# Moving the attention-output evacuation and the transposed-attention copy from the Vector engine to the Scalar engine, with a steadier row-max schedule

A Trainium2 kernel in raw Bass, reviewed for correctness before it was run.

## The reference

~~~python
import numpy as np
import jax
import jax.numpy as jnp
def _softmax(x, axis=-1):
    return jax.nn.softmax(x, axis=axis)
def _gelu(x):
    return jax.nn.gelu(x, approximate=True)
def _silu(x):
    return jax.nn.silu(x)
def _sigmoid(x):
    return jax.nn.sigmoid(x)
def _layernorm(x, axis=-1, eps=1e-05):
    m = jnp.mean(x, axis=axis, keepdims=True)
    v = jnp.var(x, axis=axis, keepdims=True)
    return (x - m) / jnp.sqrt(v + eps)
def _scatter_add(tgt, idx, src, axis=0):
    return tgt.at[idx].add(src)
def _segment_sum(src, seg, n):
    return jax.ops.segment_sum(src, seg, n)
kernel_name = 'mk_hybrid_d1_jaxref_r8_6378d1'
def setup_inputs(seed: int=0):
    np.random.seed(seed)
    _w = jnp.asarray
    def _L0_attn_a_setup():
        import jax, jax.numpy as jnp
        import numpy as np
        HDC_DIM = 512
        N_HEADS = 4
        HEAD_DIM = HDC_DIM // N_HEADS
        def _ste_sign(w):
            alpha = jnp.mean(jnp.abs(w), axis=-1, keepdims=True)
            hard = alpha * jnp.sign(w)
            hard = jnp.where(hard == 0, alpha, hard)
            return jax.lax.stop_gradient(hard - w) + w
        key = jax.random.key(seed)
        kx, kq, kk, kv = jax.random.split(key, 4)
        B, T = (4, 256)
        x = jax.random.normal(kx, (B, T, HDC_DIM), dtype=jnp.float32)
        bv_q = jax.random.normal(kq, (N_HEADS, HEAD_DIM), dtype=jnp.float32) * 0.02
        bv_k = jax.random.normal(kk, (N_HEADS, HEAD_DIM), dtype=jnp.float32) * 0.02
        bv_v = jax.random.normal(kv, (N_HEADS, HEAD_DIM), dtype=jnp.float32) * 0.02
        return {'x': x, 'bv_q': bv_q, 'bv_k': bv_k, 'bv_v': bv_v}
    _L0_attn_a_in = _L0_attn_a_setup()
    def _L0_attn_b_setup():
        import math
        import jax, jax.numpy as jnp
        import numpy as np
        NUM_HEADS = 32
        HIDDEN = 512
        HEAD_DIM = HIDDEN // NUM_HEADS
        NEG_INF = -1e+30
        def _alibi_slopes(n: int) -> jnp.ndarray:
            cp2 = 2 ** math.floor(math.log2(n))
            base = 2.0 ** (-2.0 ** (-(math.log2(cp2) - 3)))
            slopes = base ** np.arange(1, cp2 + 1, dtype=np.float64)
            if cp2 != n:
                extra_base = 2.0 ** (-2.0 ** (-(math.log2(2 * cp2) - 3)))
                rem = min(cp2, n - cp2)
                extra = extra_base ** np.arange(1, 1 + 2 * rem, 2, dtype=np.float64)
                slopes = np.concatenate([slopes, extra])
            return jnp.asarray(slopes, dtype=jnp.float32)
        key = jax.random.key(seed)
        k1, k2, k3 = jax.random.split(key, 3)
        B, S = (2, 256)
        hidden_states = jax.random.normal(k1, (B, S, HIDDEN), dtype=jnp.float32)
        Wqkv = jax.random.normal(k2, (HIDDEN, NUM_HEADS * HEAD_DIM + 2 * HEAD_DIM), dtype=jnp.float32) * 0.02
        Wo = jax.random.normal(k3, (HIDDEN, HIDDEN), dtype=jnp.float32) * 0.02
        return {'hidden_states': hidden_states, 'Wqkv': Wqkv, 'Wo': Wo}
    _L0_attn_b_in = _L0_attn_b_setup()
    def _L0_ffn_setup():
        import jax, jax.numpy as jnp
        import numpy as np
        @jax.custom_vjp
        def ste_sign(w):
            return jnp.sign(w)
        def _ste_fwd(w):
            return (jnp.sign(w), w)
        def _ste_bwd(w, g):
            mask = ((w > -1) & (w < 1)).astype(g.dtype)
            return (g * mask,)
        ste_sign.defvjp(_ste_fwd, _ste_bwd)
        key = jax.random.key(seed)
        k = jax.random.split(key, 6)
        B, S, H, O, E = (4, 256, 512, 512, 8)
        return {'x': jax.random.normal(k[0], (B, S, H), dtype=jnp.float32), 'weight': jax.random.normal(k[1], (O, H), dtype=jnp.float32) * 0.02, 'bias': jax.random.normal(k[2], (O,), dtype=jnp.float32) * 0.02, 'gate_w': jax.random.normal(k[3], (E, H), dtype=jnp.float32) * 0.02, 'in_channel_scale': jax.random.normal(k[4], (E, H), dtype=jnp.float32), 'out_channel_scale': jax.random.normal(k[5], (E, O), dtype=jnp.float32)}
    _L0_ffn_in = _L0_ffn_setup()
    _d = {'L0_attn_a_x': _L0_attn_a_in['x'], 'L0_attn_a_bv_q': _L0_attn_a_in['bv_q'], 'L0_attn_a_bv_k': _L0_attn_a_in['bv_k'], 'L0_attn_a_bv_v': _L0_attn_a_in['bv_v'], 'L0_attn_b_Wqkv': _L0_attn_b_in['Wqkv'], 'L0_attn_b_Wo': _L0_attn_b_in['Wo'], 'L0_ffn_weight': _L0_ffn_in['weight'], 'L0_ffn_bias': _L0_ffn_in['bias'], 'L0_ffn_gate_w': _L0_ffn_in['gate_w'], 'L0_ffn_in_channel_scale': _L0_ffn_in['in_channel_scale'], 'L0_ffn_out_channel_scale': _L0_ffn_in['out_channel_scale']}
    _x0 = _d['L0_attn_a_x']
    _d['L0_attn_a_x'] = jax.random.normal(jax.random.fold_in(jax.random.key(seed), 1), (2, 1024, 512), dtype=_x0.dtype)
    del _x0
    return _d
def reference(L0_attn_a_x, L0_attn_a_bv_q, L0_attn_a_bv_k, L0_attn_a_bv_v, L0_attn_b_Wqkv, L0_attn_b_Wo, L0_ffn_weight, L0_ffn_bias, L0_ffn_gate_w, L0_ffn_in_channel_scale, L0_ffn_out_channel_scale):
    def _L0_attn_a_ref(x, bv_q, bv_k, bv_v):
        import jax, jax.numpy as jnp
        import numpy as np
        HDC_DIM = 512
        N_HEADS = 4
        HEAD_DIM = HDC_DIM // N_HEADS
        def _ste_sign(w):
            alpha = jnp.mean(jnp.abs(w), axis=-1, keepdims=True)
            hard = alpha * jnp.sign(w)
            hard = jnp.where(hard == 0, alpha, hard)
            return jax.lax.stop_gradient(hard - w) + w
        B, T, D = x.shape
        H, HD = (N_HEADS, HEAD_DIM)
        scale = HD ** (-0.5)
        q_bind = _ste_sign(bv_q)
        k_bind = _ste_sign(bv_k)
        v_bind = _ste_sign(bv_v)
        xh = x.reshape(B, T, H, HD)
        Q = xh * q_bind
        K = xh * k_bind
        V = xh * v_bind
        scores = jnp.einsum('bthd,bshd->bhts', Q, K) * scale
        causal = jnp.tril(jnp.ones((T, T), dtype=bool))
        attn = jnp.where(causal, jax.nn.sigmoid(scores * 4.0), 0.0)
        out = jnp.einsum('bhts,bshd->bthd', attn, V)
        return out.reshape(B, T, D)
    def _L0_attn_b_ref(hidden_states, Wqkv, Wo):
        import math
        import jax, jax.numpy as jnp
        import numpy as np
        NUM_HEADS = 32
        HIDDEN = 512
        HEAD_DIM = HIDDEN // NUM_HEADS
        NEG_INF = -1e+30
        def _alibi_slopes(n: int) -> jnp.ndarray:
            cp2 = 2 ** math.floor(math.log2(n))
            base = 2.0 ** (-2.0 ** (-(math.log2(cp2) - 3)))
            slopes = base ** np.arange(1, cp2 + 1, dtype=np.float64)
            if cp2 != n:
                extra_base = 2.0 ** (-2.0 ** (-(math.log2(2 * cp2) - 3)))
                rem = min(cp2, n - cp2)
                extra = extra_base ** np.arange(1, 1 + 2 * rem, 2, dtype=np.float64)
                slopes = np.concatenate([slopes, extra])
            return jnp.asarray(slopes, dtype=jnp.float32)
        B, S, H = hidden_states.shape
        nH, d = (NUM_HEADS, HEAD_DIM)
        scale = d ** (-0.5)
        qkv = hidden_states @ Wqkv
        q = qkv[..., :nH * d].reshape(B, S, nH, d)
        k = qkv[..., nH * d:nH * d + d]
        v = qkv[..., nH * d + d:]
        scores = jnp.einsum('bqhd,bkd->bhqk', q, k) * scale
        pos_q = jnp.arange(S)[:, None]
        pos_k = jnp.arange(S)[None, :]
        slopes = _alibi_slopes(nH)
        alibi = slopes[:, None, None] * (pos_k - pos_q).astype(jnp.float32)
        causal = pos_k <= pos_q
        scores = jnp.where(causal[None, None], scores + alibi[None], NEG_INF)
        probs = jax.nn.softmax(scores, axis=-1)
        attn = jnp.einsum('bhqk,bkd->bqhd', probs, v).reshape(B, S, H)
        return attn @ Wo
    def _L0_ffn_ref(x, weight, bias, gate_w, in_channel_scale, out_channel_scale):
        import jax, jax.numpy as jnp
        import numpy as np
        @jax.custom_vjp
        def ste_sign(w):
            return jnp.sign(w)
        def _ste_fwd(w):
            return (jnp.sign(w), w)
        def _ste_bwd(w, g):
            mask = ((w > -1) & (w < 1)).astype(g.dtype)
            return (g * mask,)
        ste_sign.defvjp(_ste_fwd, _ste_bwd)
        B, S, H = x.shape
        xf = x.reshape(-1, H)
        router_logits = xf @ gate_w.T
        routing = jax.nn.softmax(router_logits.astype(jnp.float32), axis=1).astype(x.dtype)
        in_scale = routing @ in_channel_scale
        out_scale = routing @ out_channel_scale
        wb = ste_sign(weight)
        out = xf * in_scale @ wb.T * out_scale + bias
        return out.reshape(B, S, -1)
    x = L0_attn_a_x
    x = x + _L0_attn_a_ref(_layernorm(x, axis=-1), L0_attn_a_bv_q, L0_attn_a_bv_k, L0_attn_a_bv_v)
    x = x + _L0_ffn_ref(_layernorm(x, axis=-1), L0_ffn_weight, L0_ffn_bias, L0_ffn_gate_w, L0_ffn_in_channel_scale, L0_ffn_out_channel_scale)
    x = x + _L0_attn_b_ref(_layernorm(x, axis=-1), L0_attn_b_Wqkv, L0_attn_b_Wo)
    x = x + _L0_ffn_ref(_layernorm(x, axis=-1), L0_ffn_weight, L0_ffn_bias, L0_ffn_gate_w, L0_ffn_in_channel_scale, L0_ffn_out_channel_scale)
    return x
_drawn_inputs = setup_inputs
def setup_inputs(seed=0):
    import zlib
    import numpy as np
    out = dict(_drawn_inputs(seed))
    spreads = {}
    factors = {'L0_attn_a_bv_q': 24.415,
     'L0_attn_a_bv_k': 23.875,
     'L0_attn_b_Wqkv': 3.28,
     'L0_attn_b_Wo': 3.368,
     'L0_ffn_bias': 7.441}
    for name, (base, spread) in spreads.items():
        noise = np.random.default_rng([zlib.crc32(name.encode()), seed]).standard_normal(out[name].shape)
        drawn = base * np.exp(spread * noise) if base else spread * noise
        out[name] = jnp.asarray(drawn.astype(out[name].dtype))
    for name, factor in factors.items():
        out[name] = (out[name] * factor).astype(out[name].dtype)
    return out
~~~

## The kernel before

This version passed the check below.

Parts that the change does not touch are left out, as marked.

~~~python
from contextlib import ExitStack
import numpy as np
import concourse.bass as bass
import concourse.mybir as mybir
F32 = mybir.dt.float32
F32R = mybir.dt.float32r
BF16 = mybir.dt.bfloat16
ALU = mybir.AluOpType
ACT = mybir.ActivationFunctionType
AX = mybir.AxisListType
B, T, D = 2, 1024, 512
P = 128
NT = T // P
KT = D // P
CH = 512
NC = T // CH
TPC = CH // P
HA = 4
HB, DH = 32, 16
HP = P // 2
G = HB // 2
GQ = 4
QR = 32
E = 8
EPS = 1e-5
NEG = -1e30
R_SLOPE, R_OFF, R_MAX = 3 * DH, 3 * DH + 2, 3 * DH + 4
R_VALUE = R_SLOPE
NFIX = HP - R_SLOPE
NQS = 3
RS = 64
NPAIR = 3
NPB = 6
WORK = 2 * HA * T + 4 * TPC * CH + KT * CH
NKST = sum(2 * P * (a + 1) for a in range(NT // 2))
LEAD = 4
RATE_PERIOD = 4
MAX_RATE = 3
MOVE_BEHIND = 4
FIRST = 0
TAIL_AT = 52
KEYS_AT = 3
GROUP_ORDER = ("exp", "max", "pv", "exp", "max")
LAG = 2
def plan():
    units, events, count = [], [], {"act": 0, "dve": 0}
    def unit(who, kind, *args):
        count[who] += 1
        units.append(dict(kind=kind, args=args, who=who, order=count[who], k=len(units), slot=len(units) % NPAIR))
        events.append(("unit", units[-1]))
    def step(kind, *args):
        events.append((kind,) + args)
    def norm(b, l, c, stats=TPC):
        for t in range(TPC * (c + 1) - stats, TPC * (c + 1)):
            step("stats", b, l, t)
        step("norm", b, l, c)
    def turn(b, l, c):
        for t in range(TPC * c, TPC * (c + 1), 2):
            unit("act", "turn", b, l, t)
    def outs(b, f, *tiles):
        for t in tiles:
            unit("dve", "out", b, f, t)
            if f == 1 and t % 2 == 1:
                step("store", b, t - 1)
    def head(b):
        norm(b, 0, 0)
        turn(b, 0, 0)
        step("qT", b, 0)
    def sigs(b, m):
        for i in range(0, TPC * (m // HA + 1), 2):
            unit("act", "sig", b, m, i)
    def attn_a(b, first, last, *between):
        between = list(between)
        for m in range(first, last):
            c = m // HA
            for i in range(0, TPC * (c + 1), 2):
                unit("act", "sig", b, m, i)
                if between:
                    between.pop(0)()
            if m >= 1:
                step("weigh", b, m - 1)
    head(0)
    step("va", 0, 0)
    attn_a(0, 0, 1)
    norm(0, 0, 1)
    step("va", 0, 1)
    attn_a(0, 1, 2)
    unit("dve", "small", 0)
    step("channel_scales")
    step("sign")
    for b in range(B):
        if b == 0:
            attn_a(b, 2, 3)
            attn_a(b, 3, HA)
        else:
            step("weigh", b, 2)
            norm(b, 0, 1)
            step("va", b, 1)
        turn(b, 0, 1)
        step("qT", b, 1)
        if b == 0:
            unit("dve", "wT", 0, 0)
            unit("dve", "wT", 0, 1)
            step("halves")
        attn_a(b, HA, HA + 1)
        norm(b, 1, 0)
        attn_a(b, HA + 1, HA + 2)
        turn(b, 1, 0)
        unit("dve", "logits", b, 0, 0)
        attn_a(b, HA + 2, HA + 3, lambda: step("soft", b, 0, 0), lambda: unit("act", "rT", b, 0, 0),
               lambda: unit("dve", "ins", b, 0, 0, 0), lambda: unit("dve", "ins", b, 0, 0, 1))
        attn_a(b, HA + 3, NC * HA, *[lambda t=t: outs(b, 0, t) for t in range(TPC)])
        norm(b, 2, 0)
        step("weigh", b, NC * HA - 1)
        norm(b, 1, 1)
        turn(b, 2, 0)
        unit("dve", "q", b, 0, 0)
        turn(b, 1, 1)
        unit("dve", "logits", b, 0, 1)
        unit("dve", "q", b, 0, 1)
        step("soft", b, 0, 1)
        unit("act", "rT", b, 0, 1)
        unit("dve", "ins", b, 0, 1, 0)
        unit("dve", "ins", b, 0, 1, 1)
        unit("dve", "q", b, 0, 2)
        unit("dve", "q", b, 0, 3)
        step("stack", b, 0)
        step("stack", b, 1)
        outs(b, 0, *range(TPC, NT))
        norm(b, 2, 1)
        unit("act", "k", b, 0)
        unit("act", "v", b, 0)
        first, rest = softmax_events()
        def softmax(e):
            if e[0] == "unit":
                unit("act" if e[1] == "exp" else "dve", e[1], b, *e[2:])
                if e[1] == "mt" and e[2] == 1:
                    step("stack", b, 2)
                if e[1] == "mt" and e[2] == MOVE_BEHIND:
                    step("stack", b, 3)
            else:
                step(e[0], b, *e[1:])
        def some(n):
            for e in first[:n]:
                softmax(e)
            del first[:n]
        turn(b, 2, 1)
        for k in range(KT):
            unit("dve", "q", b, 1, k)
            some(FIRST)
        unit("act", "k", b, 1)
        some(FIRST)
        unit("act", "v", b, 1)
        some(len(first))
        tail = [lambda: norm(b, 3, 0), lambda: turn(b, 3, 0), lambda: unit("dve", "logits", b, 1, 0),
                lambda: step("soft", b, 1, 0), lambda: step("stats", b, 3, TPC),
                lambda: unit("act", "rT", b, 1, 0),
                lambda: unit("dve", "ins", b, 1, 0, 0), lambda: unit("dve", "ins", b, 1, 0, 1),
                lambda: outs(b, 1, 0), lambda: outs(b, 1, 1),
                lambda: step("stats", b, 3, TPC + 1), lambda: outs(b, 1, 2), lambda: outs(b, 1, 3)]
        if b + 1 < B:
            tail += [lambda: None, lambda: norm(b + 1, 0, 0), lambda: None,
                     lambda: turn(b + 1, 0, 0), lambda: step("qT", b + 1, 0)]
        group = 0
        for e in rest:
            softmax(e)
            if e[0] == "pv":
                group += 1
                if group > TAIL_AT and tail:
                    tail.pop(0)()
            if e == ("unit", "ot", NT - 1, 1) and b + 1 < B:
                assert not tail
                step("va", b + 1, 0)
                attn_a(b + 1, 0, 1)
        assert not tail
        norm(b, 3, 1, TPC - 2)
        if b + 1 < B:
            attn_a(b + 1, 1, 2)
        turn(b, 3, 1)
        unit("dve", "logits", b, 1, 1)
        step("soft", b, 1, 1)
        if b + 1 < B:
            sigs(b + 1, 2)
        unit("act", "rT", b, 1, 1)
        unit("dve", "ins", b, 1, 1, 0)
        unit("dve", "ins", b, 1, 1, 1)
        if b + 1 < B:
            step("weigh", b + 1, 1)
            sigs(b + 1, 3)
        outs(b, 1, *range(TPC, NT))
    return units, events
def softmax_events():
    groups = [(qt, half, kt) for qt in range(NT) for half in range(2) for kt in range(qt + 1)]
    extra = [[] for _ in groups]
    at, room_left = len(groups), 0
    first = []
    for qt in reversed(range(NT)):
        start = qt * (qt + 1) - LEAD
        if at > start:
            at, room_left = start, MAX_RATE
        us = [("mt", qt)] + [("max", qt, c, g) for c in reversed(range(qt // TPC + 1)) for g in reversed(range(G))]
        for u in us:
            if room_left == 0:
                at, room_left = at - 1, MAX_RATE - (at % RATE_PERIOD == 0)
            (extra[at] if at >= 0 else first).insert(0, ("unit",) + u)
            if u[0] == "max":
                room_left -= 1
    ev = []
    waiting = []
    for n, (qt, half, kt) in enumerate(groups):
        ahead = extra[n]
        waiting.append((qt, half, kt))
        exps = [("unit", "exp", qt, half, kt, gp) for gp in range(2)]
        for what in GROUP_ORDER:
            if what == "exp":
                ev.append(exps.pop(0))
            elif what == "max" and ahead:
                ev.append(ahead.pop(0))
            elif what == "pv" and len(waiting) > LAG:
                q2, h2, k2 = waiting.pop(0)
                ev.append(("pv", q2, h2, k2))
                ev += after(q2, h2, k2)
        ev += ahead
    for q2, h2, k2 in waiting:
        ev.append(("pv", q2, h2, k2))
        ev += after(q2, h2, k2)
    return first, put_off(ev)
def after(qt, half, kt):
    if kt < qt:
        return []
    return [("late", 1, ("unit", "ot", qt, half))] + ([("late", 2, ("unit", "tt", qt)), ("late", 3, ("unit", "wo", qt))] if half == 1 else [])
def put_off(ev):
    out, late = [], []
    for e in ev:
# ... lines 235 to 237 left out
        out.append(e)
        if e[0] == "pv":
            for x in late:
                x[0] -= 1
# ... lines 242 to 244 left out
def build(nc, x_in, bv_q, bv_k, bv_v, wqkv_in, wo_in, w_in, bias_in, gate_in, ics_in, ocs_in, cq_in, ramp_in, out):
    units, events = plan()
    with ExitStack() as ctx:
        def sb(name, shape, dt=F32):
            return ctx.enter_context(nc.sbuf_tensor(name, shape, dt))
        def psum(name, shape, dt=F32):
            return ctx.enter_context(nc.psum_tensor(name, shape, dt))
        def sem(name):
            return ctx.enter_context(nc.semaphore(name))
# ... lines 254 to 257 left out
        with nc.sbuf_tensor("xn", [P, NT, D], F32) as xn:
            pass
        qT_hi = sb("qT_hi", [P, NC, KT, CH], F32R)
        with nc.sbuf_tensor("work", [P, WORK], F32) as work:
            pass
        with nc.sbuf_tensor("before_early", [P, WORK - KT * CH], F32):
            with nc.sbuf_tensor("q_early", [P, KT, CH], F32R) as q_early:
# ... lines 265 to 268 left out
        with nc.sbuf_tensor("signs", [P, 2, KT, D], F32) as signs:
# ... lines 270 to 273 left out
        wk = sb("wk", [P, KT, 2, HP])
        wo = sb("wo", [P, KT, D])
        wT = sb("wT", [P, KT, D], F32R)
        narrow = sb("narrow", [P, T + 2 * D], F32R)
        rT = narrow[0:RS, 0:T]
        scales = narrow[0:RS, T:T + 2 * D].rearrange("r (a n) -> r a n", a=2)
        gateT = sb("gateT", [P, KT, E])
# ... lines 281 to 312 left out
        NQS_WORDS = G * 2 * P
        assert NQS_WORDS == HA * T == 2 * TPC * CH
        def area(at, *shape):
            n = int(np.prod(shape))
            names = "abcd"[:len(shape)]
# ... lines 318 to 421 left out
        PV_PER = sum(2 * (q + 1) for q in range(NT))
        MASKS = TPC
        def pv_index(b, qt, half, kt):
            return b * PV_PER + qt * (qt + 1) + half * (qt + 1) + kt
        def diag_widths(c, i):
            return max(i * P - c * CH, 0)
        @block.sync
        def _(eng):
            xv = x_in.rearrange("b (t p) d -> b p t d", p=P)
            ov = out.rearrange("b (t p) d -> b p t d", p=P)
            def move_stack(b, a):
                if b == 0 and a == 0:
                    eng.wait_ge(cq_ready, 1)
                eng.wait_ge(*took_at(unit_of["q", b, a // 2, KT - 1]))
                if a >= NQS:
                    eng.wait_ge(filled, last_exp(b, 2 * (a - NQS) + 1)["k"] + 1)
                for j in range(2):
                    r = j * HP + R_SLOPE
                    for i in range(2):
                        at = (2 * i + j) * NFIX
                        eng.dma_start(qs_words[r:r + NFIX, a % NQS, :, i * P:(i + 1) * P],
                                      cq[at:at + NFIX, :, :].bitcast(F32)).then_inc(stack_moved[a], 16)
                lo = a % 2 * 2 * P
                for hh in range(8):
# ... lines 446 to 474 left out
        def _(eng):
# ... lines 476 to 516 left out
            def stage_a_values(b, c):
                eng.wait_ge(setup_out, 2)
                if b > 0 and c == 0:
                    eng.wait_ge(pv_done, b * PV_PER)
                for t in range(TPC * c, TPC * (c + 1)):
                    eng.wait_ge(xn_ready, normed(b, 0, t))
# ... lines 523 to 543 left out
            for e in events:
# ... lines 545 to 550 left out
                elif e[0] == "halves":
                    eng.wait_ge(*took_at(unit_of["wT", 0, 1]))
                    eng.wait_ge(aw_masked, MASKS * HA)
                    eng.memset(kst_all[HP:P, 0, :].bitcast(F32), 0.0).then_inc(halves_zeroed, 1)
                    eng.wait_ge(halves_zeroed, 1)
                    eng.memset(kst_all[0:HP, 1, :].bitcast(F32), 0.0).then_inc(halves_zeroed, 1)
                    eng.wait_ge(halves_zeroed, 2)
                elif e[0] == "unit" and e[1]["kind"] == "sig":
                    mask(e[1])
                elif e[0] == "unit" and e[1]["kind"] == "k":
                    stack_keys(*e[1]["args"])
        @block.scalar
        def _(eng):
# ... lines 564 to 575 left out
                for half in range(2):
                    w = wqkv[:, kt, 0:HB * DH].rearrange("p (m h n) -> p m h n", m=KT, h=2)
                    eng.dma_start(w[:, :, half, :],
                                  wqkv_in[kt * P:(kt + 1) * P, half * D // 2:(half + 1) * D // 2]
                                  .rearrange("p (m n) -> p m n", m=KT)).then_inc(big_loaded, 16)
            eng.dma_start(wqkv[:, :, HB * DH:], wqkv_in.rearrange("(k p) n -> p k n", p=P)[:, :, HB * DH:]
                          ).then_inc(big_loaded, 16)
            eng.dma_start(wo[:, :, :], wo_in.rearrange("(k p) n -> p k n", p=P)).then_inc(big_loaded, 16)
            eng.dma_start(ramp[:, :], ramp_in).then_inc(big_loaded, 16)
            for e in events:
                if e[0] == "sign":
                    eng.wait_ge(w_in_sem, 16)
                    eng.activation(wsg, wraw, ACT.Sign).then_inc(sign_ready, 1)
                if e[0] == "soft":
                    _, b, f, c = e
                    mine = slice(TPC * c, TPC * (c + 1))
                    eng.wait_ge(*took_at(unit_of["logits", b, f, c]))
                    eng.activation(lexp[:, mine, :], lsub[:, mine, :], ACT.Exp).then_inc(exp_ready, 1)
                if e[0] != "unit":
                    continue
                u = e[1]
                kind, args, bank = u["kind"], u["args"], pair[u["slot"]]
                if kind in ("turn", "sig", "rT", "out", "q", "k", "v", "exp"):
                    eng.wait_ge(filled, u["k"] + 1)
                if kind == "turn":
                    _, l, t = args
                    at = t % TPC * P
                    eng.activation(norm_T(l, t // TPC)[:, :, at:at + 2 * P], bank[:, :, :].rearrange("p a (b q) -> p (a b) q", b=2),
                                   ACT.Copy).then_inc(act_took, 1)
                elif kind == "sig":
                    b, m, i = args
                    c = m // HA
                    if m >= 2 and i == 0:
                        eng.wait_ge(av_done, b * HA * NC + m - 1)
                    if i + 1 < TPC * c:
                        eng.activation(aw[m % 2][:, i:i + 2, :], bank[:, :, :], ACT.Sigmoid).then_inc(act_took, 1)
                    else:
                        w0, w1 = diag_widths(c, i), diag_widths(c, i + 1)
                        eng.activation(aw[m % 2][:, i, w0:CH], bank[:, 0, w0:CH], ACT.Sigmoid)
                        eng.activation(aw[m % 2][:, i + 1, w1:CH], bank[:, 1, w1:CH], ACT.Sigmoid).then_inc(act_took, 1)
                elif kind == "rT":
                    c = args[2]
                    eng.activation(rT[:, c * CH:(c + 1) * CH], bank[0:RS, 0, :], ACT.Copy).then_inc(act_took, 1)
                elif kind == "ins":
                    b, f, c, kp = args
                    eng.wait_ge(*took_at(u))
                    if c >= 1 and kp == 0:
                        eng.wait_ge(filled, unit_of["out", b, f, TPC * c - 1]["k"] + 1)
                    eng.activation(h_hi[:, 2 * kp:2 * kp + 2, :], hf[c][:, kp, :, :], ACT.Copy).then_inc(hi_ready, 1)
                elif kind == "out":
                    b, f, t = args
                    if t % TPC >= 2:
                        eng.wait_ge(xf_added, tile_index(b, f, t - 2) + 1)
                    eng.activation(osb[f][t // TPC][:, t % 2, :], bank[:, 1, :], ACT.Copy).then_inc(os_ready, 1)
                elif kind == "q":
                    b, c, k = args
                    eng.activation(qT_hi[:, c, k, :], bank[:, 0, :], ACT.Copy).then_inc(qT_split, 1)
                elif kind == "k":
                    b, c = args
                    if c > 0:
                        eng.wait_ge(filled, unit_of["v", b, c - 1]["k"] + 1)
                        eng.wait_ge(keys_step, 5 * (b * NC + c - 1) + 1)
                    eng.activation(kv, bank[:, 0, :], ACT.Copy).then_inc(act_took, 1)
                elif kind == "v":
                    b, c = args
                    eng.activation(vb[:, TPC * c:TPC * (c + 1), 0:DH],
                                   bank[:, 0, :].rearrange("p (t d) -> p t d", d=P)[:, :, R_VALUE:R_VALUE + DH],
                                   ACT.Copy).then_inc(act_took, 1)
                elif kind == "exp":
                    b, n = args[0], exp_index[u["k"]]
                    if n == KEYS_AT:
                        eng.wait_ge(kst_ready, (b + 1) * NT)
                    if n in (NPB - 2, NPB - 1):
                        eng.wait_ge(stack_moved[0], 16 * 28 * (b + 1))
                        eng.wait_ge(stack_moved[1], 16 * 28 * (b + 1))
                    if n >= NPB:
                        _, qt, half, kt, _ = exp_list[b][n - NPB]["args"]
                        eng.wait_ge(pv_done, pv_index(b, qt, half, kt) + 1)
                    eng.activation(pb[:, n % NPB, :, :], bank[:, :, :], ACT.Exp).then_inc(act_took, 1)
        @block.tensor
        def _(eng):
            def room(u):
                if u["k"] >= NPAIR:
                    eng.wait_ge(*took_at(units[u["k"] - NPAIR]))
            eng.wait_ge(const_ready, 11)
            eng.wait_ge(bind_step, 7)
            eng.transpose(aux[0][:, 0:HA], qks[:, :], ident[0:HA, 0:HA]).then_inc(setup_pe, 1)
            for h in range(HA):
                mm = eng.matmul(aux[1][:, h * P:(h + 1) * P], sel[:, h, :], bnd[:, 2, :], start=True, stop=True)
            mm.then_inc(setup_pe, 1)
            def weigh(b, m):
                c, h = divmod(m, HA)
                n = b * HA * NC + m
                eng.wait_ge(*took_at(unit_of["sig", b, m, TPC * (c + 1) - 2]))
                eng.wait_ge(aw_masked, MASKS * (n + 1))
                eng.wait_ge(va_ready, NT * b + TPC * (c + 1))
                if m >= 2:
                    eng.wait_ge(xa_added, n - 1)
                elif b > 0:
                    eng.wait_ge(ot_ready, 2 * NT * b)
                for t in range(TPC * c, TPC * c + TPC):
                    lo = (t - TPC * c) * P
                    for i in range(t + 1):
                        mm = eng.matmul(aux[n % 2][:, lo:lo + P], aw[m % 2][:, i, lo:lo + P],
                                        va[:, i, h * P:(h + 1) * P], start=(i == 0), stop=(i == t))
                mm.then_inc(av_done, 1)
            def pv(b, qt, half, kt):
                if kt == 0 and qt * 2 + half >= 2:
                    eng.wait_ge(ot_ready, (b * NT + qt) * 2 + half - 1)
                for gp in range(2):
                    u = unit_of["exp", b, qt, half, kt, gp]
                    eng.wait_ge(*took_at(u))
                    for i in range(2):
                        j = 2 * gp + i
                        mm = eng.matmul(aux[half][j * QR:(j + 1) * QR, :], vb[:, kt, :],
                                        pb[:, exp_index[u["k"]] % NPB, i, :], start=(kt == 0), stop=(kt == qt),
                                        tile_position=(0, j * QR))
                mm.then_inc(pv_done, 1)
            for e in events:
                if e[0] == "weigh":
                    weigh(*e[1:])
                if e[0] == "pv":
                    pv(*e[1:])
                if e[0] != "unit":
                    continue
# ... lines 701 to 703 left out
                room(u)
                if kind == "small":
                    eng.wait_ge(small_loaded, 32)
                    eng.matmul(bank[:, 0, :], ones1[:, :], bias1[:, :], start=True, stop=True)
                    for kt in range(KT):
                        mm = eng.transpose(bank[:, 1, kt * E:(kt + 1) * E], gate[:, kt * P:(kt + 1) * P],
                                           ident[0:E, 0:E])
                elif kind == "wT":
                    _, kp = args
                    eng.wait_ge(sign_ready, 1)
                    for kt in (2 * kp, 2 * kp + 1):
                        for o in range(KT):
                            mm = eng.transpose(bank[:, kt % 2, o * P:(o + 1) * P], wsg[:, o, kt * P:(kt + 1) * P],
                                               ident[:, :])
                elif kind == "turn":
                    _, l, t0 = args
                    for t in (t0, t0 + 1):
# ... lines 721 to 745 left out
                elif kind == "ins":
                    _, f, c, kp = args
                    eng.wait_ge(*took_at(unit_of["rT", b, f, c]))
                    for i in range(2):
                        k = 2 * kp + i
# ... lines 751 to 772 left out
                elif kind == "v":
                    _, c = args
                    eng.wait_ge(*took_at(unit_of["k", b, c]))
                    for t in range(TPC):
                        mm = eng.transpose(bank[:, 0, t * P:(t + 1) * P], kv[:, t * P:(t + 1) * P], ident[:, :])
# ... lines 778 to 797 left out
                elif kind == "exp":
                    _, qt, half, kt, gp = args
                    g = (2 * half + gp) * GQ
                    eng.wait_ge(max_moved[qt % 2], 16 * 4 * ((b * NT + qt) // 2 + 1))
                    eng.wait_ge(*took_at(unit_of["v", b, NC - 1]))
                    for i in range(2):
                        mm = eng.matmul(bank[:, i, :], kst[qt // 2][:, i, kt * P:(kt + 1) * P],
# ... lines 805 to 811 left out
                elif kind == "ot":
                    _, qt, half = args
                    eng.wait_ge(ot_ready, (b * NT + qt) * 2 + half + 1)
                    for g in range(GQ):
                        mm = eng.transpose(bank[:, 0, g * P:(g + 1) * P], otS[:, half, g * P:(g + 1) * P], ident[:, :])
                elif kind == "tt":
                    _, qt = args
                    eng.wait_ge(*took_at(unit_of["ot", b, qt, 1]))
                    for kt in range(KT):
                        mm = eng.transpose(bank[:, 0, kt * P:(kt + 1) * P], att[:, kt * P:(kt + 1) * P], ident[:, :])
                elif kind == "wo":
                    _, qt = args
                    eng.wait_ge(*took_at(unit_of["tt", b, qt]))
                    for kt in range(KT):
                        mm = eng.matmul(bank[:, 0, :], attT[:, kt * P:(kt + 1) * P], wo[:, kt, :],
                                        start=(kt == 0), stop=(kt == KT - 1))
                mm.then_inc(filled, 1)
        @block.vector
        def _(eng):
# ... lines 831 to 846 left out
            eng.wait_ge(setup_pe, 1)
            eng.tensor_copy(wqk[:, :], aux[0][:, 0:HA]).then_inc(setup_out, 1)
            eng.wait_ge(setup_pe, 2)
            eng.tensor_copy(vbc[:, :], aux[1][:, :]).then_inc(setup_out, 1)
            eng.wait_ge(const_ready, 11)
            eng.tensor_reduce(key_scale[:, 1:2], ident[:, R_VALUE:HP], AX.X, ALU.add).then_inc(key_scale_step, 1)
# ... lines 853 to 865 left out
            def tile_ready(b, l, t):
# ... lines 867 to 870 left out
                elif l == 2:
                    eng.wait_ge(xf_added, tile_index(b, 0, t) + 1)
                else:
                    eng.wait_ge(*took_at(unit_of["wo", b, t]))
            def norm(b, l, c):
                n = norm_order[b, l, c]
# ... lines 877 to 909 left out
            for e in events:
# ... lines 911 to 916 left out
                elif e[0] == "norm":
                    norm(*e[1:])
                elif e[0] == "qT":
                    _, b, c = e
                    eng.wait_ge(*turned(b, 0, TPC * c + TPC - 1))
                    for h in range(HA):
                        eng.tensor_scalar(qT[:, h, c * CH:(c + 1) * CH], xnT[:, h, c * CH:(c + 1) * CH],
                                          wqk[:, h:h + 1], None, ALU.mult).then_inc(qT_ready, 1)
                elif e[0] == "weigh":
                    _, b, m = e
                    c, h = divmod(m, HA)
                    n = b * HA * NC + m
                    xs = x[:, TPC * c:TPC * c + TPC, h * P:(h + 1) * P]
                    eng.wait_ge(av_done, n + 1)
                    eng.tensor_tensor(xs, aux[n % 2][:, :].rearrange("p (t q) -> p t q", q=P), xs, ALU.add
                                      ).then_inc(xa_added, 1)
                elif e[0] == "soft":
                    route(*e[1:])
                elif e[0] == "pv":
                    _, b, qt, half, kt = e
                    if kt == qt:
                        eng.wait_ge(pv_done, pv_index(b, qt, half, kt) + 1)
                        if qt > 0:
                            eng.wait_ge(filled, unit_of["ot", b, qt - 1, half]["k"] + 1)
                        eng.tensor_copy(otS[:, half, :], aux[half][:, :]).then_inc(ot_ready, 1)
                if e[0] != "unit":
                    continue
                u = e[1]
                kind, args, bank = u["kind"], u["args"], pair[u["slot"]]
                b = args[0]
                if kind in ("small", "wT", "logits", "ins", "max", "mt", "ot", "tt", "wo"):
                    eng.wait_ge(filled, u["k"] + 1)
                if kind == "small":
                    eng.tensor_copy(bias_bc[:, :], bank[:, 0, :]).then_inc(bias_copied, 1)
                    eng.tensor_copy(gateT[:, :, :], bank[:, 1, 0:KT * E].rearrange("p (k e) -> p k e", e=E)
                                    ).then_inc(dve_took, 1)
                elif kind == "wT":
                    _, kp = args
                    eng.tensor_copy(wT[:, 2 * kp:2 * kp + 2, :], bank[:, :, :]).then_inc(dve_took, 1)
                elif kind == "logits":
                    _, f, c = args
                    mine = slice(TPC * c, TPC * (c + 1))
                    lg = bank[:, 0, 0:TPC * E].rearrange("p (t e) -> p t e", e=E)
                    eng.tensor_reduce(lmax[:, mine], lg, AX.X, ALU.max).then_inc(soft_step, 1)
                    eng.wait_ge(soft_step, 6 * ffn_index(b, f, c) + 1)
                    eng.tensor_tensor(lsub[:, mine, :], lg, lmax[:, mine].unsqueeze(2).to_broadcast([P, TPC, E]),
                                      ALU.subtract).then_inc(dve_took, 1)
                elif kind == "ins":
                    _, f, c, kp = args
                    if f == 1 and c == 0 and kp == 0:
                        for a in range(NT // 2):
                            eng.wait_ge(stack_moved[a], 16 * 28 * (b + 1))
                    eng.tensor_tensor(hf[c][:, kp, :, :], bank[:, :, :],
                                      norm_T(2 * f + 1, c)[:, 2 * kp:2 * kp + 2, :], ALU.mult).then_inc(dve_took, 1)
                    eng.wait_ge(hi_ready, 2 * ffn_index(b, f, c) + kp + 1)
                    eng.tensor_tensor(h_lo[:, 2 * kp:2 * kp + 2, :], hf[c][:, kp, :, :],
                                      h_hi[:, 2 * kp:2 * kp + 2, :].bitcast(F32), ALU.subtract).then_inc(lo_ready, 1)
                elif kind == "out":
# ... lines 975 to 977 left out
                    eng.wait_ge(os_ready, n + 1)
                    eng.tensor_tensor(o, bank[:, 0, :], o, ALU.mult).then_inc(dve_took, 1)
                    eng.wait_ge(*took_at(u))
                    eng.wait_ge(biased, n + 1)
                    eng.tensor_tensor(x[:, t, :], o, x[:, t, :], ALU.add).then_inc(xf_added, 1)
                elif kind == "q":
                    _, c, k = args
                    eng.wait_ge(qT_split, (b * NC + c) * KT + k + 1)
                    eng.tensor_tensor(qT_lo[c][:, k, :], bank[:, 0, :], qT_hi[:, c, k, :].bitcast(F32), ALU.subtract
                                      ).then_inc(dve_took, 1)
                elif kind == "k":
                    _, c = args
# ... lines 990 to 994 left out
                    for n, r in enumerate((QR, HP + QR)):
                        eng.tensor_copy(kst[-1][r:r + DH, n, cols], keys[r:r + DH, cols]).then_inc(keys_step, 1)
                        eng.wait_ge(keys_step, 5 * (b * NC + c) + 2 * n + 2)
                        eng.tensor_tensor(keys[r:r + DH, cols], keys[r:r + DH, cols],
                                          kst[-1][r:r + DH, n, cols].bitcast(F32), ALU.subtract).then_inc(keys_step, 1)
                elif kind == "max":
                    _, qt, c, g = args
                    w = min(CH, (qt + 1) * P - c * CH)
                    o = mx[:, qt % 2, c, :] if qt >= TPC else nmx[:, qt % 2, :]
                    if 2 <= qt < TPC and g == 0:
                        eng.wait_ge(filled, unit_of["mt", b, qt - 2]["k"] + 1)
                    o = o.rearrange("p (j g) -> p j g", j=2)[:, :, g]
                    eng.tensor_reduce(o, bank[:, :, 0:w], AX.X, ALU.max, negate=True).then_inc(dve_took, 1)
                    if c == qt // TPC and g == G - 1 and qt >= TPC:
                        eng.wait_ge(*took_at(u))
                        eng.wait_ge(filled, unit_of["mt", b, qt - 2]["k"] + 1)
                        eng.tensor_tensor(nmx[:, qt % 2, :], mx[:, qt % 2, 0, :], mx[:, qt % 2, 1, :], ALU.min
                                          ).then_inc(max_ready, 1)
                elif kind == "mt":
                    _, qt = args
                    if qt >= 2 or b > 0:
                        eng.wait_ge(max_moved[qt % 2], 16 * 4 * ((b * NT + qt) // 2))
                    eng.tensor_copy(mT_hi[:, qt % 2, :], bank[0:HB, 0, 0:P]).then_inc(max_split, 1)
                    eng.wait_ge(max_split, b * NT + qt + 1)
                    eng.tensor_tensor(mT_lo[:, qt % 2, :], bank[0:HB, 0, 0:P], mT_hi[:, qt % 2, :].bitcast(F32),
                                      ALU.subtract).then_inc(dve_took, 1)
                elif kind == "ot":
                    _, qt, half = args
                    o = bank[:, 0, :].rearrange("p (h d) -> p h d", d=QR)
                    eng.reciprocal(rec[:, half, :].unsqueeze(2), o[:, :, DH:DH + 1]).then_inc(rec_ready, 1)
                    eng.wait_ge(rec_ready, (b * NT + qt) * 2 + half + 1)
                    if qt > 0 and half == 0:
                        eng.wait_ge(filled, unit_of["tt", b, qt - 1]["k"] + 1)
                    eng.tensor_tensor(att[:, half * D // 2:(half + 1) * D // 2].rearrange("p (h d) -> p h d", d=DH),
                                      o[:, :, 0:DH], rec[:, half, :].unsqueeze(2).to_broadcast([P, HB // 2, DH]),
                                      ALU.mult).then_inc(dve_took, 1)
                elif kind == "tt":
                    _, qt = args
                    if qt > 0:
                        eng.wait_ge(filled, unit_of["wo", b, qt - 1]["k"] + 1)
                    eng.tensor_copy(attT[:, :], bank[:, 0, :]).then_inc(dve_took, 1)
                elif kind == "wo":
                    _, qt = args
                    eng.tensor_tensor(x[:, qt, :], bank[:, 0, :], x[:, qt, :], ALU.add).then_inc(dve_took, 1)
def split12(v):
    hi = (((v.view(np.uint32) + np.uint32(0x800)) >> np.uint32(12)) << np.uint32(12)).view(np.float32)
    return hi, v - hi
def constants():
    base = 2.0 ** (-2.0 ** (-(np.log2(HB) - 3)))
    slope = (base ** np.arange(1, HB + 1, dtype=np.float64)).astype(np.float32)
    cq = np.zeros((2, 2, NFIX, G, P), np.float32)
    ramp = np.zeros((P, T), np.float32)
    for j in range(2):
        for g in range(G):
            half, gp, g4 = g // 8, g // 4 % 2, g % 4
            s = slope[16 * half + 4 * g4 + 2 * gp + j]
            for a in range(2):
                cq[a, j, 0, g, :], cq[a, j, 1, g, :] = split12(np.full(P, s, np.float32))
                off = (-s.astype(np.float64) * (a * P + np.arange(P))).astype(np.float32)
# ... lines 1054 to 1058 left out
_INS = ["L0_attn_a_x", "L0_attn_a_bv_q", "L0_attn_a_bv_k", "L0_attn_a_bv_v", "L0_attn_b_Wqkv", "L0_attn_b_Wo",
        "L0_ffn_weight", "L0_ffn_bias", "L0_ffn_gate_w", "L0_ffn_in_channel_scale", "L0_ffn_out_channel_scale"]
def kernel(**inputs):
# ... lines 1062 to 1067 left out
    args = [nc.dram_tensor(n, a.shape, mybir.dt.from_np(a.dtype), kind="ExternalInput").ap() for n, a in arrays.items()]
    out = nc.dram_tensor("out_0_dram", (B, T, D), F32, kind="ExternalOutput").ap()
# ... lines 1070 to 1073 left out
~~~

## The change

In the ALiBi softmax phase the Vector engine carries the row-max reductions as well as several PSUM copies. The change moves two of those copies, `otS` out of `aux[half]` and `attT` out of the `tt` bank, to the Scalar engine as `ACT.Copy` activations. It relabels `tt` as an "act" unit to match. It also drops the periodic lower max rate, so that up to three max units accompany every group, and it makes the place of the third stack move a parameter whose value leaves that move where it was.

~~~diff
--- before.py
+++ after.py
@@ -33,10 +33,10 @@
 NPB = 6
 WORK = 2 * HA * T + 4 * TPC * CH + KT * CH
 NKST = sum(2 * P * (a + 1) for a in range(NT // 2))
 LEAD = 4
-RATE_PERIOD = 4
 MAX_RATE = 3
+THIRD_BEHIND = 1
 MOVE_BEHIND = 4
 FIRST = 0
 TAIL_AT = 52
 KEYS_AT = 3
@@ -132,10 +132,10 @@
         unit("act", "v", b, 0)
         first, rest = softmax_events()
         def softmax(e):
             if e[0] == "unit":
-                unit("act" if e[1] == "exp" else "dve", e[1], b, *e[2:])
-                if e[1] == "mt" and e[2] == 1:
+                unit("act" if e[1] in ("exp", "tt") else "dve", e[1], b, *e[2:])
+                if e[1] == "mt" and e[2] == THIRD_BEHIND:
                     step("stack", b, 2)
                 if e[1] == "mt" and e[2] == MOVE_BEHIND:
                     step("stack", b, 3)
             else:
@@ -150,8 +150,10 @@
             some(FIRST)
         unit("act", "k", b, 1)
         some(FIRST)
         unit("act", "v", b, 1)
+        if THIRD_BEHIND < 0:
+            step("stack", b, 2)
         some(len(first))
         tail = [lambda: norm(b, 3, 0), lambda: turn(b, 3, 0), lambda: unit("dve", "logits", b, 1, 0),
                 lambda: step("soft", b, 1, 0), lambda: step("stats", b, 3, TPC),
                 lambda: unit("act", "rT", b, 1, 0),
@@ -200,9 +202,9 @@
             at, room_left = start, MAX_RATE
         us = [("mt", qt)] + [("max", qt, c, g) for c in reversed(range(qt // TPC + 1)) for g in reversed(range(G))]
         for u in us:
             if room_left == 0:
-                at, room_left = at - 1, MAX_RATE - (at % RATE_PERIOD == 0)
+                at, room_left = at - 1, MAX_RATE
             (extra[at] if at >= 0 else first).insert(0, ("unit",) + u)
             if u[0] == "max":
                 room_left -= 1
     ev = []
@@ -590,13 +592,20 @@
                     _, b, f, c = e
                     mine = slice(TPC * c, TPC * (c + 1))
                     eng.wait_ge(*took_at(unit_of["logits", b, f, c]))
                     eng.activation(lexp[:, mine, :], lsub[:, mine, :], ACT.Exp).then_inc(exp_ready, 1)
+                if e[0] == "pv":
+                    _, b, qt, half, kt = e
+                    if kt == qt:
+                        eng.wait_ge(pv_done, pv_index(b, qt, half, kt) + 1)
+                        if qt > 0:
+                            eng.wait_ge(filled, unit_of["ot", b, qt - 1, half]["k"] + 1)
+                        eng.activation(otS[:, half, :], aux[half][:, :], ACT.Copy).then_inc(ot_ready, 1)
                 if e[0] != "unit":
                     continue
                 u = e[1]
                 kind, args, bank = u["kind"], u["args"], pair[u["slot"]]
-                if kind in ("turn", "sig", "rT", "out", "q", "k", "v", "exp"):
+                if kind in ("turn", "sig", "rT", "out", "q", "k", "v", "exp", "tt"):
                     eng.wait_ge(filled, u["k"] + 1)
                 if kind == "turn":
                     _, l, t = args
                     at = t % TPC * P
@@ -640,8 +649,13 @@
                     b, c = args
                     eng.activation(vb[:, TPC * c:TPC * (c + 1), 0:DH],
                                    bank[:, 0, :].rearrange("p (t d) -> p t d", d=P)[:, :, R_VALUE:R_VALUE + DH],
                                    ACT.Copy).then_inc(act_took, 1)
+                elif kind == "tt":
+                    b, qt = args
+                    if qt > 0:
+                        eng.wait_ge(filled, unit_of["wo", b, qt - 1]["k"] + 1)
+                    eng.activation(attT, bank[:, 0, :], ACT.Copy).then_inc(dve_took, 1)
                 elif kind == "exp":
                     b, n = args[0], exp_index[u["k"]]
                     if n == KEYS_AT:
                         eng.wait_ge(kst_ready, (b + 1) * NT)
@@ -931,21 +945,14 @@
                     eng.tensor_tensor(xs, aux[n % 2][:, :].rearrange("p (t q) -> p t q", q=P), xs, ALU.add
                                       ).then_inc(xa_added, 1)
                 elif e[0] == "soft":
                     route(*e[1:])
-                elif e[0] == "pv":
-                    _, b, qt, half, kt = e
-                    if kt == qt:
-                        eng.wait_ge(pv_done, pv_index(b, qt, half, kt) + 1)
-                        if qt > 0:
-                            eng.wait_ge(filled, unit_of["ot", b, qt - 1, half]["k"] + 1)
-                        eng.tensor_copy(otS[:, half, :], aux[half][:, :]).then_inc(ot_ready, 1)
                 if e[0] != "unit":
                     continue
                 u = e[1]
                 kind, args, bank = u["kind"], u["args"], pair[u["slot"]]
                 b = args[0]
-                if kind in ("small", "wT", "logits", "ins", "max", "mt", "ot", "tt", "wo"):
+                if kind in ("small", "wT", "logits", "ins", "max", "mt", "ot", "wo"):
                     eng.wait_ge(filled, u["k"] + 1)
                 if kind == "small":
                     eng.tensor_copy(bias_bc[:, :], bank[:, 0, :]).then_inc(bias_copied, 1)
                     eng.tensor_copy(gateT[:, :, :], bank[:, 1, 0:KT * E].rearrange("p (k e) -> p k e", e=E)
@@ -1027,13 +1034,8 @@
                         eng.wait_ge(filled, unit_of["tt", b, qt - 1]["k"] + 1)
                     eng.tensor_tensor(att[:, half * D // 2:(half + 1) * D // 2].rearrange("p (h d) -> p h d", d=DH),
                                       o[:, :, 0:DH], rec[:, half, :].unsqueeze(2).to_broadcast([P, HB // 2, DH]),
                                       ALU.mult).then_inc(dve_took, 1)
-                elif kind == "tt":
-                    _, qt = args
-                    if qt > 0:
-                        eng.wait_ge(filled, unit_of["wo", b, qt - 1]["k"] + 1)
-                    eng.tensor_copy(attT[:, :], bank[:, 0, :]).then_inc(dve_took, 1)
                 elif kind == "wo":
                     _, qt = args
                     eng.tensor_tensor(x[:, qt, :], bank[:, 0, :], x[:, qt, :], ALU.add).then_inc(dve_took, 1)
 def split12(v):
~~~

## The check

The check is the build for the chip, then a run in the instruction-level simulator with its race detector on. The run must end, and the outputs must be finite and agree with the reference within bounds. The ways it can end:

A. it passes
B. a data race: two accesses to the same memory (SBUF, PSUM or DRAM) that nothing orders, a PSUM bank conflict among them
C. a semaphore race: a wait that different increments can meet, or an increment or clear that is not ordered with a wait and can change what the wait sees
D. deadlock or hang: instructions wait on each other for ever, whether the build finds the cycle, the simulator stops, or the run times out
E. NaN or inf turns up in an output or on the way
F. wrong values: finite, but they differ from the reference by more than the check allows
G. a read of memory that was never written or still holds another tile's data, or an access out of bounds
H. the build refuses the kernel: no space, an operand or instruction that the hardware rules do not allow, or a check of the builder such as low-precision accumulation
I. the chip stops the program with an error

## The review, before the run

**Least trusted: the semaphore of `tt`.** `unit("act" if e[1] in ("exp", "tt") else "dve", ...)` now gives `tt` an order number in the act count. `took_at` is not shown. It takes only the unit, and every other unit's increment agrees with its `who`, so for `tt` it must now return `act_took` with that order. The new Scalar branch, however, ends with `eng.activation(attT, bank[:, 0, :], ACT.Copy).then_inc(dve_took, 1)`. After the first `tt`, `act_took` is one short and `dve_took` is one too high. `dve_took` also has two writers, Scalar and Vector, that nothing orders.

**Trip around the first `tt` (b=0, qt=0).** With LAG 2 and a late count of 2, `tt(0)` is placed after the pv in group 5's turn. Working the schedule back from qt=7 at three per group, `extra[5]` holds max3, max3' (the last column of qt 3), mt3 and one max of qt 4. The units are:
- k0: exp
- k0+1: max3
- k0+2: tt
- k0+3: exp
- k0+4: max3'
- k0+5: mt3
- k0+6: max4
- k0+7: exp of group 6

**Early release through `dve_took`.**
- `room(k0+4)` waits for max3 on `dve_took`. Scalar's `tt` increment and Vector's max3 increment are unordered, so either one can meet this wait. If `tt` comes first, PE refills the bank that Vector is still reducing.
- `room(k0+5)` waits for `tt` on `act_took`. Only the exp at k0+3 brings the count there, so a different unit's increment meets that wait.
- The fill of mt3 must wait for max3'. If that hidden wait uses `took_at`, the extra increment means max3 alone already reaches the count. PE could then transpose `nmx` while Vector is writing its last column.

**Shortage on `act_took`.** `room(k0+6)` needs `act_took` to count the exp at k0+3, which is order(tt)+1. The count stands at order(tt), and the next act unit is k0+7, which PE has not filled. If the run gets that far, PE waits on Scalar and Scalar waits on `filled`, for ever. The race on `dve_took` comes before this point, and a detector that follows semaphores should name it first.

**otS on Scalar.** This looks safe.
- The copy waits `pv_done` for the diagonal group, and waits `filled` of the previous `ot` before overwriting `otS`.
- PE's pv and `ot` wait `ot_ready`, which now has Scalar as its single writer.
- The count is still 2·NT per batch, so `weigh`'s `ot_ready, 2 * NT * b` holds.
- Scalar's program order places it after exps that are already filled, so there is no new cycle. By that order and those waits, no second engine reads `aux[half]` while PE writes it.

**attT reuse.** The wait on `filled` of `wo` at qt-1 was carried over, and `filled` counts PE units in order. The Vector branch and its entry in the `filled` list are gone, so the copy happens once.

**Schedule.** A constant MAX_RATE moves max and `mt` units. `nmx` and `mT_hi` still have their waits on the `mt` two tiles back and on `max_moved`. `THIRD_BEHIND = 1` repeats the old condition, and the added `if THIRD_BEHIND < 0` is dead. Stack 3 still follows mt 4 and needs only exps of qt ≤ 1, so there is no cycle through the sync queue.

**Operands and numerics.** The Trainium skill's PSUM page lets ScalarE read PSUM, and a Copy of the same data should give the same values. `attT` is passed unsliced where it used to be `attT[:, :]`. `kv` and `wsg` are passed that way too, but the declaration of `attT` is not shown, so a small build risk remains.

Chances: A 2%, B 10%, C 60%, D 22%, E 0%, F 1%, G 1%, H 4%, I 0%.
Forecast: C

## The result

The version failed with a semaphore race.

~~~text
SemaphoreRace: Activation (I-991) increments semaphore 125:dve_took from 93 to 94 and is not ordered after PE (I-3503)'s wait for it >= 93, which can be met by DVE (I-10093) (incremented it to 93) and also by this update: on hardware the wait may pass after either.
~~~

## The repair

A later version passed the same check. Against the failing version:

~~~diff
--- before.py
+++ after.py
@@ -648,19 +648,19 @@
                 elif kind == "v":
                     b, c = args
                     eng.activation(vb[:, TPC * c:TPC * (c + 1), 0:DH],
                                    bank[:, 0, :].rearrange("p (t d) -> p t d", d=P)[:, :, R_VALUE:R_VALUE + DH],
                                    ACT.Copy).then_inc(act_took, 1)
                 elif kind == "tt":
                     b, qt = args
                     if qt > 0:
                         eng.wait_ge(filled, unit_of["wo", b, qt - 1]["k"] + 1)
-                    eng.activation(attT, bank[:, 0, :], ACT.Copy).then_inc(dve_took, 1)
+                    eng.activation(attT, bank[:, 0, :], ACT.Copy).then_inc(act_took, 1)
                 elif kind == "exp":
                     b, n = args[0], exp_index[u["k"]]
                     if n == KEYS_AT:
                         eng.wait_ge(kst_ready, (b + 1) * NT)
                     if n in (NPB - 2, NPB - 1):
                         eng.wait_ge(stack_moved[0], 16 * 28 * (b + 1))
                         eng.wait_ge(stack_moved[1], 16 * 28 * (b + 1))
                     if n >= NPB:
                         _, qt, half, kt, _ = exp_list[b][n - NPB]["args"]
~~~

## Why

**The fault.** The change makes `tt` an "act" unit: `unit("act" if e[1] in ("exp", "tt") else "dve", ...)`. It therefore takes its order number from the act count and none from the dve count. The moved copy still ends with `eng.activation(attT, bank[:, 0, :], ACT.Copy).then_inc(dve_took, 1)`. From the first `tt` on, `dve_took` carries an increment that the plan does not count. It also has two writers, Scalar and Vector. `act_took` is one short.

**The number 93, counted from the plan for b=0.**
- The dve units before the softmax schedule number 25: `small` 1, `wT` 2, `logits` 2, `ins` 4, `out` 8, `q` 8.
- `first` holds 49: 15 maxes of qt 2, and 16 maxes plus one `mt` each for qt 1 and qt 0. The sum is 74.
- Group 0 adds 4 and groups 1 to 4 add 3 each, which makes 90. `ot(0,0)` and `ot(0,1)` make 92.
- The first max of group 5, a qt 3 column, is therefore dve unit 93. The pv event in that group's turn (the pv of group 3, by `LAG = 2`) follows it, and then the late `tt(0)`.

Call that group's first exp k0. Max 93 is k0+1, `tt(0)` is k0+2, the second exp is k0+3 and the next max is k0+4. `room` for k0+4 reads `eng.wait_ge(*took_at(units[u["k"] - NPAIR]))` with `NPAIR = 3`, so PE waits for k0+1, that is `dve_took` >= 93.

Vector's max waits only for `filled` of k0+1. Scalar's copy waits for `filled` of k0+2 and for nothing that Vector does in that max. In the recorded run the Vector increment came first (to 93) and the Scalar one second (93 to 94). Nothing orders the second after PE's wait, so either could have met it. This is the message: the wait at 93, the DVE update to 93 and the Activation update to 94 fit the count.

**What lay behind it (not run).** Let `tt(0)` have act order T. In code order come exp k0+3 (order T+1), max k0+4, `mt` k0+5, max k0+6 and exp k0+7. Before filling k0+6, PE waits in `room` for `act_took` >= T+1. With `tt` counted elsewhere, `act_took` stands at T after exp k0+3. Scalar's next increment of it is exp k0+7, which waits for `filled`, and PE gives that only after k0+6. PE waits for Scalar and Scalar for PE.

**The repair.** Its one changed line, `.then_inc(act_took, 1)`, is a real cure. Each of the two semaphores again has a single writer, whose increments come in the order the plan counts. `dve_took` >= 93 can then be met only by Vector's 93rd take. Waits on `tt`, such as `wo`'s `eng.wait_ge(*took_at(unit_of["tt", b, qt]))`, are met by `tt` itself. The repaired version passed the same check.

The move of `otS`, the constant `MAX_RATE`, `THIRD_BEHIND` and the edits to the two `filled` lists remain in the passing version and are not the cause. The schedule only settles at which count the race appears.

**Not settled.** The bodies of `took_at` and part of `put_off` are not printed. The agreement at 93 and the passing repair support the reading used here. The message does not tie I-3503 to a unit by name; the tie is by count.

## On a chip

It would do harm, though no chip run is shown. By the code, Scalar's early increment could let PE refill a bank that Vector is still reducing, which the Trainium skill's PSUM page says raises a collision error and can return wrong data. By the counts, the shortage on `act_took` would then hang PE and Scalar whatever the timing.

## The review in hindsight

The review was right, in cause and in letter. The deciding step was to set the unit's label against the increment of the moved copy: `tt` takes its order in the act count, while its activation increments `dve_took`. It then built the schedule around the first `tt` and named the wait: "`room(k0+4)` waits for max3 on `dve_took`. Scalar's `tt` increment and Vector's max3 increment are unordered, so either one can meet this wait." Counted through, that max is dve unit 93, the value in the message.

It also put the race ahead of the stall on `act_took`, since the wait at k0+4 comes before the one at k0+6. That order separated C from D.

One small gap: the offsets were left relative to k0. Carrying the dve count from the start of the plan would have given 93 as a checkable value. The doubt about `attT` passed unsliced did not matter, and the `THIRD_BEHIND` branch was rightly called dead: both remain in the passing version.

## What to carry to other kernels

When work moves from one engine to another under hand-written semaphores, check that the completion increment moves with it: the plan's owner label, the engine that runs the unit and the semaphore it increments must all agree. A progress counter read as "the n-th unit is done" needs increments ordered as the plan counts them, which is simplest to keep with one in-order writer. A stray increment can release later waits on its counter one count early, and the counter that lost it falls short, so count both semaphores over the first trip that uses the moved unit.
